# A change to a kernel

A Trainium2 kernel in raw Bass. Each change is traced through the code before it is run; then its result is given, and at the end why.

## The inputs

From the reference program:

~~~python
kernel_name = 'mk_adaln_attn_ffn_d1_seqx_r8_677b2c'
~~~

The reference program's inputs, by name, type and shape:

~~~text
x: float32 [32, 32, 512]
itok_B_0_7: int32 [32]
itok_B_2182_4065: int32 [32]
itok_Bx16_0_63: int32 [32, 16]
itok_B_207_1644: int32 [32]
_lenS: int32 [32]
L0_cond_W_sess: float32 [8, 32, 64]
L0_cond_b_sess: float32 [8, 64]
L0_cond_W2: float32 [64, 32]
L0_cond_b2: float32 [32]
L0_attn_w_down: float32 [128, 512]
L0_attn_b_down: float32 [128]
L0_attn_w_up: float32 [512, 128]
L0_attn_b_up: float32 [512]
L0_attn_gate1: float32 []
L0_attn_hy_in_w: float32 [552, 128]
L0_attn_hy_conv_w: float32 [288, 1, 7]
L0_attn_hy_conv_b: float32 [288]
L0_attn_hy_dt_bias: float32 [4]
L0_attn_hy_A_log: float32 [4]
L0_attn_hy_D: float32 [4]
L0_attn_hy_fcD_w: float32 [4, 256]
L0_attn_hy_norm_w: float32 [256]
L0_attn_hy_out_w: float32 [128, 256]
L0_cond2_Wq: float32 [4096, 512]
L0_cond2_Wk: float32 [1024, 512]
L0_cond2_Wv: float32 [1024, 512]
L0_cond2_Wo: float32 [512, 4096]
L0_cond2_q_norm_w: float32 [128]
L0_cond2_k_norm_w: float32 [128]
L0_cond2_k_cache: float32 [64, 32, 8, 128]
L0_cond2_v_cache: float32 [64, 32, 8, 128]
L0_ffn_Wq: float32 [64, 512]
L0_ffn_Wr: float32 [48, 64]
L0_ffn_aux_keys: float32 [128, 64]
L0_ffn_aux_values: float32 [128, 512]
L0_ffn_Wvd: float32 [32, 512]
L0_ffn_Wvu: float32 [512, 32]
L0_ffn_Wu1: float32 [128, 512]
L0_ffn_bu1: float32 [128]
L0_ffn_Wu2: float32 [1, 128]
L0_ffn_bu2: float32 [1]
L0_ffn_gate_w1: float32 []
L0_ffn_gate_bias: float32 []
L0_ffn_log_rel: float32 [128]
~~~

## The kernel

This version passes the check below. Parts that the changes do not touch are left out, as marked.

~~~python
from contextlib import ExitStack
import numpy as np
import concourse.bass as bass
from concourse import mybir
F32 = mybir.dt.float32
F16 = mybir.dt.float16
BF16 = mybir.dt.bfloat16
I32 = mybir.dt.int32
ACT = mybir.ActivationFunctionType
ALU = mybir.AluOpType
AXX = mybir.AxisListType.X
SP = mybir.EngineType.SP
ds = bass.ds
P = 128
B, S, HID = 32, 32, 512
TOK = B * S
HALF = TOK // 2
KC = HID // P
SESS, CHID = 8, 64
DM, DIN, DST, NH, DCONV = 128, 256, 16, 4, 7
PADL = S + DCONV - 1
D, HQ, HK = 128, 32, 8
REP = HQ // HK
PAGES, NPP = 64, 16
LC = NPP * S
LK = LC + S
BOT, RDIM, NSLOT, TOPK, VB = 64, 48, 128, 8, 32
SCALE = 1.0 / float(np.sqrt(D))
THETA = 10000.0
TILES = TOK // P
BPT = P // S
PACK_A = [
# ... lines 33 to 39 left out
PACK_B = [
    ("ident", P), ("iota", LC),
]
PACK_C = [
# ... lines 44 to 47 left out
def columns(pack):
    at, out = 0, {}
    for name, n in pack:
        out[name] = (at, n)
        at += n
    return out, at
COL_A, COLS_A = columns(PACK_A)
COL_B, COLS_B = columns(PACK_B)
COL_C, COLS_C = columns(PACK_C)
PI2_A, PI2_B = 6.28125, 0.0019350051879882812
PI2_C = float(2 * np.pi - PI2_A - PI2_B)
ROUND = 12582912.0
PI = 3.1415925
NEG = -1e30
EPS_HYDRA, EPS_QK = 1e-5, 1e-6
INTS = 4 * B
NPAIR = B // 2
NCHAIN = 44
KTILES, VTILES, QTILES = 16, 16, 16
WCOLS = 512
WTILES = 8
WSCALE = 256.0
QTURNS = 4
WSLOTS = [("wkT", n) for n in range(2)] + [("wvT", n) for n in range(2)] + [("wqT", n) for n in range(HK)]
UNITS = B * HK
def adaln_attention_ffn(nc, t):
    with ExitStack() as ctx:
        def sem(name):
            return ctx.enter_context(nc.semaphore(name))
        def sb(stack, name, shape, dt=F32):
            return stack.enter_context(nc.sbuf_tensor(name, shape, dt))
        psum = ctx.enter_context(nc.psum_tensor("psum", [P, 8, 512], F32))
        def bank(n):
            return psum[:, n, :]
# ... lines 82 to 92 left out
        with ExitStack() as c1:
# ... lines 94 to 96 left out
            with ExitStack() as s1:
# ... lines 98 to 115 left out
                with ExitStack() as st:
# ... lines 117 to 127 left out
                    E = sb(st, "E", [P, TILES * NH, S])
                    W12 = sb(st, "W12", [P, 2, TILES, S])
                    M = sb(st, "M", [P, TILES * NH, P])
# ... lines 131 to 133 left out
            with ExitStack() as st:
                KT = sb(st, "KT", [P, PAGES * HK * S])
# ... lines 136 to 157 left out
        with ExitStack() as st:
# ... lines 159 to 171 left out
            AV = sb(st, "AV", [NSLOT, VB])
# ... lines 173 to 187 left out
        def A(name, rows=P, lo=0):
            a, n = COL_A[name]
            return pka[lo:lo + rows, a:a + n]
        def G(name, rows=P, lo=0):
            a, n = COL_B[name]
            return pkb[lo:lo + rows, a:a + n]
        def C(name, rows=P, lo=0):
            a, n = COL_C[name]
            return pkc[lo:lo + rows, a:a + n]
# ... lines 197 to 207 left out
        s_u = sem("s_u")
        s_hd = sem("s_hd")
        s_pr, s_xp = sem("s_pr"), sem("s_xp")
        s_dtp, s_nv, s_ey = sem("s_dtp"), sem("s_nv"), sem("s_ey")
        s_zp, s_zs, s_cv, s_xs = sem("s_zp"), sem("s_zs"), sem("s_cv"), sem("s_xs")
        s_R, s_seg, s_E, s_GG, s_W = sem("s_R"), sem("s_seg"), sem("s_E"), sem("s_GG"), sem("s_W")
        s_xt, s_xe, s_T, s_M = sem("s_xt"), sem("s_xe"), sem("s_T"), sem("s_M")
        s_r, s_t, s_y, s_yz, s_ysq = sem("s_r"), sem("s_t"), sem("s_y"), sem("s_yz"), sem("s_ysq")
        s_ss0, s_rr, s_rb, s_hy = sem("s_ss0"), sem("s_rr"), sem("s_rb"), sem("s_hy")
        s_al, s_hf, s_up, s_x2 = sem("s_al"), sem("s_hf"), sem("s_up"), sem("s_x2")
        s_w, s_wh, s_wl = [sem("s_w0"), sem("s_w1")], sem("s_wh"), sem("s_wl")
        s_xh, s_xl, s_pkc = sem("s_xh"), sem("s_xl"), sem("s_pkc")
        s_pj, s_sq, s_ab, s_po, s_ss = sem("s_pj"), sem("s_sq"), sem("s_ab"), sem("s_po"), sem("s_ss")
        s_add, s_kr1, s_kr2, s_kb = sem("s_add"), sem("s_kr1"), sem("s_kr2"), sem("s_kb")
        s_kst, s_qst = sem("s_kst"), [sem("s_qst0"), sem("s_qst1")]
        s_s32, s_sl = sem("s_s32"), sem("s_sl")
        s_ve, s_vst = sem("s_ve"), [sem("s_vst0"), sem("s_vst1"), sem("s_vst2"), sem("s_vst3")]
        s_rms, s_rq = sem("s_rms"), sem("s_rq")
        s_KT, s_in, s_v = [sem(f"s_KT{n}") for n in range(4)], sem("s_in"), [sem("s_v0"), sem("s_v1")]
        s_kh, s_kl, s_qh, s_ql = sem("s_kh"), sem("s_kl"), sem("s_qh"), sem("s_ql")
        s_kc, s_msk = sem("s_kc"), sem("s_msk")
        s_sc, s_mx, s_nb, s_ex = sem("s_sc"), sem("s_mx"), sem("s_nb"), sem("s_ex")
        s_rc, s_pn, s_tp, s_pt, s_p4 = sem("s_rc"), sem("s_pn"), sem("s_tp"), sem("s_pt"), sem("s_p4")
        s_pv, s_ov, s_t4 = sem("s_pv"), sem("s_ov"), sem("s_t4")
        s_ost = [sem("s_ost0"), sem("s_ost1")]
        s_wo = [sem("s_wo0"), sem("s_wo1")]
        s_oin, s_oin2 = [sem("s_oin0"), sem("s_oin1")], [sem("s_oin20"), sem("s_oin21")]
        s_woh, s_wol, s_oh, s_ol, s_hg = sem("s_woh"), sem("s_wol"), sem("s_oh"), sem("s_ol"), sem("s_hg")
        s_hp, s_ht, s_htt, s_hT, s_bn = sem("s_hp"), sem("s_ht"), sem("s_htt"), sem("s_hT"), sem("s_bn")
        s_fp, s_fe, s_fa = sem("s_fp"), sem("s_fe"), sem("s_fa")
        s_rsp, s_rse, s_asp, s_ase = sem("s_rsp"), sem("s_rse"), sem("s_asp"), sem("s_ase")
# ... lines 239 to 243 left out
        block = ctx.enter_context(nc.Block())
        def after(eng, sem, value):
            if not isinstance(value, int) or value > 0:
                eng.wait_ge(sem, value)
        def page_number(eng, b, n):
            return eng.value_load(table[0:1, ds(NPP * b + n, 1)], min_val=0, max_val=PAGES - 1)
        def bc(ap, axis, shape):
            return ap.unsqueeze(axis).to_broadcast(shape)
        def score(j):
            return psum[:, 2 * (j % 2):2 * (j % 2) + 2, :].rearrange("p a n -> p (a n)")[:, 0:LK]
        def by_batch(ap):
            return ap.rearrange("p (b s) -> p b s", s=S)
        ko = [stage[:, 2 * h:2 * h + 2, :].rearrange("p a n -> p (a n)").rearrange("p (b g s) -> p b g s", g=HK, s=S)
              for h in range(2)]
        sqp = [[stage[:, n, :].bitcast(BF16).rearrange("p (l b r s) -> p l b r s", l=2, r=REP, s=S)[:, l] for l in range(2)]
               for n in range(2)]
        sq32 = [ab[:, 2, n, :] for n in range(2)]
        qor = [stage[:, 2 + n, :].rearrange("p (b r s) -> p b r s", r=REP, s=S) for n in range(2)]
        ksq = [vo[:, n, :] for n in range(2)]
        diag = [vo[:, 2 + n, :].rearrange("p (a c) -> p a c", c=P) for n in range(2)]
        def start_load(eng, b):
            eng.dma_start(qland[:, :], t["q_s"][ds(b, 1)].rearrange("a p n -> p (a n)")).then_inc(s_in, 16)
            eng.dma_start(kland[:, :], t["k_s"][ds(b, 1)].rearrange("a p n -> p (a n)")).then_inc(s_in, 16)
        def landed(par, h):
            return oland[:, par, B // 2 * h:B // 2 * (h + 1)].rearrange("p b (r s) -> p b r s", r=REP)
        def head_major(part, h):
            return part[:, :, HALF * h:HALF * h + HALF].rearrange("p r (b s) -> p b r s", s=S)
        def gather(eng, j, q):
            with eng.Fori(4 * q, 4 * q + 4) as p:
                sid = eng.value_load(ints[0:1, ds(2 * p + j, 1)], min_val=0, max_val=SESS - 1)
                eng.dma_start(wgat[S * j:S * j + S, ds(p, 1), CHID * j:CHID * j + CHID],
                              t["wsess"][ds(sid, 1), :, :].rearrange("a c h -> c a h")).then_inc(s_gather[q], 16)
        @block.sync
        def _(sp):
            sp.dma_start(ints[:, :], t["ints"]).then_inc(s_ids, 16)
            sp.dma_start(pka[:, :], t["packa"]).then_inc(s_pka, 16)
# ... lines 280 to 290 left out
            def load_weights(n):
                if n >= 2:
                    sp.wait_ge(s_wh, n - 1)
                    sp.wait_ge(s_wl, n - 1)
                name, at = WSLOTS[n]
                sp.dma_start(wland[:, n % 2], t[name].rearrange("(k p) n -> p k n", p=P)[:, :, WCOLS * at:WCOLS * at + WCOLS]).then_inc(s_w[n % 2], 16)
# ... lines 297 to 300 left out
            for h in range(2):
                sp.wait_ge(s_po, 12 + 4 * h)
                for q in range(2):
                    done = s_kst if h == 0 else s_qst[q]
                    sp.dma_start(kv[:, 16 * h + 8 * q:16 * h + 8 * q + 8, :],
                                 ko[h][:, 8 * q:8 * q + 8].rearrange("p b g s -> p b (g s)")).then_inc(done, 16)
            for n in range(VTILES):
                s0, m = n // TILES, n % TILES
# ... lines 309 to 321 left out
            def load_keys(b):
                after(sp, s_ql, 3 * b)
                start_load(sp, b)
            def load_values(b, par):
                numbers = nc.values_load_multi_w_load_instructions(table[0:1, ds(NPP * b, NPP)], engines=(SP,),
                                                                 min_val=0, max_val=PAGES - 1)[1]
                after(sp, s_pv, 8 * b - 8)
                sp.dma_start(vring[0:S, par, BPT, :], t["v_s"][ds(S * b, S), :]).then_inc(s_v[par], 16)
                for n, page in enumerate(numbers):
                    sp.dma_start(vring[S * (n % BPT):S * (n % BPT) + S, par, n // BPT, :],
                                 pages[ds(page, 1)].rearrange("a s n -> s (a n)")).then_inc(s_v[par], 16)
            def store(b, par):
                sp.wait_ge(s_ov, 8 * b + 8)
                sp.dma_start(t["o_s"][ds(b, 1)].rearrange("a p n -> p (a n)"), oring[:, par, :]).then_inc(s_ost[par], 16)
            sp.wait_ge(s_pj, KTILES + VTILES + QTURNS * QTILES)
            sp.wait_ge(s_ss, KTILES + 16)
            for n in range(4):
                sp.wait_ge(s_vst[n], 16 * VTILES // 4)
            load_values(0, 0)
            sp.wait_ge(s_po, KTILES + QTURNS * QTILES)
            sp.wait_ge(s_qst[0], 16 * (HK + 1))
            sp.wait_ge(s_qst[1], 16 * (HK + 1))
# ... lines 344 to 353 left out
            def load_output_weights(g):
                sp.dma_start(wolands[g % 2],
                             t["woT"][REP * D * g:REP * D * (g + 1), :].rearrange("(h p) n -> p h n", p=P)).then_inc(s_wo[g % 2], 16)
            def load_outputs(g, lo, hi, done):
                sp.dma_start(oland[:, g % 2, lo:hi, :], ov[:, lo:hi, P * g:P * g + P]).then_inc(done[g % 2], 16)
            sp.wait_ge(s_kc, NPP * B)
            load_output_weights(0)
# ... lines 361 to 386 left out
        def _(pool):
# ... lines 388 to 392 left out
            pool.wait_ge(s_xT, 16)
            with pool.Fori(0, 2) as h:
                for k in range(KC):
                    pool.wait_ge(s_cT, KC * h + k + 1)
# ... lines 397 to 405 left out
            pool.memset(M[:, :, :], 0.0).then_inc(s_hz, 1)
            with pool.Fori(0, 2) as i:
                pool.wait_ge(s_W, 16 * i + 16)
                pool.wait_ge(s_seg, 2 * i + 2)
                w4 = bc(W12[:, 1], 2, [P, TILES, NH, S])
                d4 = bc(dtd[:, 1].rearrange("p (a h) -> p a h", h=NH), 3, [P, TILES, NH, S])
                pool.tensor_tensor(T12[:, 1].rearrange("p (a h) s -> p a h s", h=NH), w4, d4, ALU.mult).then_inc(s_T, 1)
                pool.wait_ge(s_T, 3 * i + 2)
                pool.tensor_tensor(T12[:, 0], T12[:, 0], T12[:, 1], ALU.add).then_inc(s_T, 1)
            for n in range(2 * KC):
                h, k = n // KC, n % KC
                sl = slice(HALF * h, HALF * h + HALF)
                pool.wait_ge(s_xh, n + 1)
                pool.tensor_tensor(x16[:, 1, k, sl], x2T[:, k, sl], x16[:, 0, k, sl], ALU.subtract).then_inc(s_xl, 1)
            for n in range(KTILES):
                pool.wait_ge(s_ab, n + 1)
                pool.tensor_tensor(ab[:, n % 3, 0, :], ab[:, n % 3, 0, :], ab[:, n % 3, 1, :], ALU.add).then_inc(s_add, 1)
            def pool_queries(i, pages=False):
                for n in range(QTILES):
                    m, r = n // 4, n % 4
                    if r == 0:
                        pool.wait_ge(s_qst[m % 2], 32 * i + 16 * (m // 2 + 1))
                    pool.wait_ge(s_ab, KTILES + QTILES * i + n + 1)
                    pool.tensor_tensor(qor[m % 2][:, :, r, :], by_batch(ab[:, n % 2, 0, :]),
                                       by_batch(ab[:, n % 2, 1, :]), ALU.add).then_inc(s_po, 1)
                    if pages:
                        pc = QTILES * i + n
                        pool.wait_ge(s_kh, pc + 1)
                        pool.tensor_tensor(K16[:, ds(2 * pc, 2), 1, :], vo[:, n % 4, :].rearrange("p (a n) -> p a n", a=2),
                                           K16[:, ds(2 * pc, 2), 0, :], ALU.subtract).then_inc(s_kl, 1)
            with pool.Fori(0, 2) as i:
                pool_queries(i, pages=True)
            pool_queries(2)
            pool_queries(3)
            def normalise(n, slot):
                pool.wait_ge(s_rc, n + 1)
                pool.sem_inc(s_seen, 1)
                pool.tensor_scalar(prob[:, slot, :], prob[:, slot, :], ri[:, slot:slot + 1], 1.0,
                                   ALU.mult, ALU.mult).then_inc(s_pn, 1)
            def split_queries(b, par, part):
                if part == 0:
                    pool.wait_ge(s_qh, 2 * b + 2)
                if part < 2:
                    half = slice(HQ * S // 2 * part, HQ * S // 2 * (part + 1))
                    pool.tensor_tensor(q16[:, par, 1, half], qland[:, half], q16[:, par, 0, half], ALU.subtract).then_inc(s_ql, 1)
                else:
                    pool.tensor_tensor(kring16[:, par, NPP, 1, :], kland[:, :], kring16[:, par, NPP, 0, :],
                                       ALU.subtract).then_inc(s_ql, 1)
            for part in range(3):
                split_queries(0, 0, part)
            normalise(0, 0)
            normalise(1, 1)
            def pool_turn(i):
                for j in range(16):
                    n = 16 * i + j
                    if not (isinstance(i, int) and n + 2 >= UNITS):
                        normalise(n + 2, (j + 2) % 4)
                    b = j // 8 + 1
                    if j % 8 in (1, 2, 3) and not (isinstance(i, int) and 2 * i + b >= B):
                        split_queries(2 * i + b, b % 2, j % 8 - 1)
# ... lines 466 to 472 left out
        def _(act):
# ... lines 474 to 483 left out
            with act.Fori(0, 2) as h:
# ... lines 485 to 494 left out
                act.activation(xmid[:, :].rearrange("p (s b) -> p b s", b=B)[:, ds(16 * h, 16), :],
                               by_batch(bank(6)), ACT.Gelu, bias=A("bdown")).then_inc(s_xm, 1)
            def split_weights(n, par):
                par %= 2
                act.wait_ge(s_w[par], 8 * n + 16 - 8 * par)
                after(act, s_pj, WTILES * (n - 1))
                act.activation(w16[:, par, 0], wland[:, par], ACT.Copy, scale=WSCALE).then_inc(s_wh, 1)
            act.wait_ge(s_hz, 4)
            with act.Fori(0, 2) as i:
                for n, (dst, c) in enumerate([(bcpad, None), (xpad, 0), (xpad, 1)]):
                    for h in range(2):
                        act.wait_ge(s_pr, 6 * i + 2 * n + h + 1)
                        src = bank(2 * n + h)[0:3 * DST] if c is None else bank(2 * n + h)
                        out = bcpad[:, 16 * h:16 * h + 16, DCONV - 1:] if c is None else \
                            xpad[:, c, 16 * h:16 * h + 16, DCONV - 1:]
                        act.activation(out, by_batch(src), ACT.Copy).then_inc(s_xp, 1)
                act.wait_ge(s_nv, i + 1)
                act.activation(dtv[:, 2, :], dtv[:, 1, :], ACT.Exp).then_inc(s_ey, 1)
# ... lines 513 to 520 left out
                for h in range(2):
                    act.wait_ge(s_seg, 2 * i + h + 1)
                    act.activation(E[:, 16 * h:16 * h + 16, :], by_batch(bank(h)), ACT.Exp).then_inc(s_E, 1)
                for c in range(2):
                    act.wait_ge(s_cv, 3 * i + c + 2)
# ... lines 526 to 542 left out
            def key_rms(n):
                act.wait_ge(s_ss, n + 1)
                act.activation(kms[:, n, :], bank(6 + n % 2)[:, 0:4], ACT.Sqrt, bias=eps_qk[:, :]).then_inc(s_kr1, 1)
            for n in range(KTILES):
                act.wait_ge(s_pj, n + 1)
                if n >= 2:
                    act.wait_ge(s_ss, n - 1)
                act.activation(ksq[n % 2], bank(n % 4), ACT.Square, scale=1 / WSCALE).then_inc(s_sq, 1)
                if n % WTILES == 1:
                    split_weights(n // WTILES + 1, n // WTILES + 1)
                if n >= 1:
                    key_rms(n - 1)
            key_rms(KTILES - 1)
            act.wait_ge(s_ss, KTILES)
            act.wait_ge(s_kb, KTILES)
            for n in range(VTILES):
# ... lines 559 to 561 left out
                act.activation(vo[:, n % 4, :], bank(n % 4), ACT.Copy, scale=1 / WSCALE).then_inc(s_ve, 1)
                if n % WTILES == 1:
                    split_weights(3 + n // WTILES, 3 + n // WTILES)
            act.wait_ge(s_kst, 32)
            def load_pages(pc, at):
                act.wait_ge(s_kl, pc + 1)
                act.dma_start(vo[:, at % 4, :].rearrange("p (a n) -> p a n", a=2),
                              t["kcT"].rearrange("d a g s -> d a (g s)")[:, ds(2 * pc, 2)]).then_inc(s_KT[at % 4], 16)
            def act_queries(i, pages=False):
                if pages:
                    for n in range(3):
                        load_pages(QTILES * i + n, n)
                for n in range(QTILES):
                    m, r = n // 4, n % 4
                    act.wait_ge(s_pj, KTILES + VTILES + QTILES * i + n + 1)
                    act.wait_ge(s_sl, QTILES * i + n + 1)
                    act.activation(sq32[n % 2], bank(n % 4), ACT.Square, scale=1 / WSCALE).then_inc(s_s32, 1)
                    if r == 0:
                        act.wait_ge(s_ss, KTILES + 4 * i + m - 1)
                    act.activation(sqp[m % 2][0][:, :, r, :], by_batch(bank(n % 4)), ACT.Square, scale=1 / WSCALE).then_inc(s_sq, 1)
                    slot = 4 + 2 * i + n // WTILES
                    if n % WTILES == 1 and not (isinstance(i, int) and slot == len(WSLOTS) - 1):
                        split_weights(slot + 1, n // WTILES + 1)
                    if pages:
                        pc = QTILES * i + n
                        act.wait_ge(s_KT[n % 4], 64 * i + 16 * (n // 4) + 16)
                        act.activation(K16[:, ds(2 * pc, 2), 0, :], vo[:, n % 4, :].rearrange("p (a n) -> p a n", a=2),
                                       ACT.Copy).then_inc(s_kh, 1)
                        if n + 3 < QTILES:
                            load_pages(pc + 3, n + 3)
            for n in range(4):
                act.wait_ge(s_vst[n], 16 * VTILES // 4)
            act.sem_inc(s_kl, 4)
            act.sem_inc(s_sl, 2)
            with act.Fori(0, 2) as i:
                act_queries(i, pages=True)
            act_queries(2)
            act_queries(3)
            act.wait_ge(s_ss, KTILES + 16)
            act.activation(rq[:, :], bank(7)[:, 0:B * HK], ACT.Sqrt, bias=eps_qk[:, :]).then_inc(s_rms, 1)
            def exponentials(n, col, slot):
                act.wait_ge(s_nb, n + 1)
                act.activation(prob[:, slot, :], prob[:, slot, :], ACT.Exp, bias=nb[:, slot:slot + 1],
                               scale=rq[:, col], accum_out=rs[:, slot:slot + 1]).then_inc(s_ex, 1)
            def split_queries(b, par):
                act.wait_ge(s_in, 32 * b + 32)
                after(act, s_sc, 8 * b - 8)
                act.activation(q16[:, par, 0, :], qland[:, :], ACT.Copy).then_inc(s_qh, 1)
            def split_new_keys(b, par):
                act.activation(kring16[:, par, NPP, 0, :], kland[:, :], ACT.Copy).then_inc(s_qh, 1)
            act.wait_ge(s_ab, KTILES + QTURNS * QTILES)
            act.wait_ge(s_qst[0], 16 * (HK + 1))
            act.wait_ge(s_qst[1], 16 * (HK + 1))
# ... lines 615 to 620 left out
            def act_turn(i):
                for j in range(16):
# ... lines 623 to 625 left out
                    act.activation(pT4[:, j % 2, :], bank(6 + (j + 1) % 2)[0:S, P:2 * P], ACT.Copy).then_inc(s_p4, 1)
                    if not (isinstance(i, int) and n + 2 >= UNITS):
                        exponentials(n + 2, ds(n + 2, 1) if not isinstance(i, int) else slice(n + 2, n + 3), (j + 2) % 4)
                    if not (isinstance(i, int) and n == 0):
                        jj = (j - 1) % 16
                        act.wait_ge(s_pv, n)
# ... lines 632 to 692 left out
        def _(dve):
            done = [0]
            def prep(ins):
                done[0] += 1
                ins.then_inc(s_prep, 1)
                dve.wait_ge(s_prep, done[0])
            dve.wait_ge(s_ids, 16)
            prep(dve.tensor_copy(intf[:, :], ints[:, :]))
# ... lines 701 to 708 left out
            done[0] += 2 + KC
            dve.wait_ge(s_prep, done[0])
            dve.wait_ge(s_bias, 1)
            for j in range(2):
                dve.tensor_copy(bias1[CHID * j:CHID * j + CHID, :], bank(7)[CHID * j:CHID * j + CHID, j:B:2]).then_inc(s_prep, 1)
            done[0] += 2
            dve.wait_ge(s_prep, done[0])
            prep(dve.tensor_tensor(by_batch(ang[:, :]), bc(intf[:, 3 * B:4 * B], 2, [P, B, S]),
                                   bc(A("srow"), 1, [P, B, S]), ALU.add))
# ... lines 718 to 736 left out
            def rope_tables():
                for n in range(4):
                    sine = n % 2
                    dve.wait_ge(s_sin, 2 - sine)
                    dve.tensor_scalar(tabs[:, n, :], turns[:, 1 - sine, :], A("qnw") if n < 2 else A("knw"),
                                      A("sign") if sine else 1 / WSCALE, ALU.mult, ALU.mult).then_inc(s_tab, 1)
            for h in range(2):
                for p in range(8):
# ... lines 745 to 751 left out
                for k in range(KC):
                    dve.wait_ge(s_co, 8 * KC * h + 7 * KC + k + 1)
                    out = condT[:, k, HALF * h:HALF * h + HALF].rearrange("p (b s) -> p b s", s=S)
                    dve.tensor_tensor(out, by_batch(bank(2 + k)), bc(A("b2"), 1, [P, 16, S]), ALU.add).then_inc(s_ca, 1)
                    dve.wait_ge(s_ca, KC * h + k + 1)
                    dve.tensor_tensor(out, out, bc(tmask[:, k, 16 * h:16 * h + 16], 2, [P, 16, S]),
                                      ALU.mult).then_inc(s_cT, 1)
            def split_weights(n, par):
                par %= 2
                dve.wait_ge(s_wh, n + 1)
                dve.scalar_tensor_tensor(out=w16[:, par, 1], in0=wland[:, par], scalar=WSCALE, in1=w16[:, par, 0],
                                         op0=ALU.mult, op1=ALU.subtract).then_inc(s_wl, 1)
            dve.wait_ge(s_xm, 2)
            dve.tensor_copy(u[:, :], xmid[:, :]).then_inc(s_u, 1)
# ... lines 766 to 769 left out
                def step(ins):
                    steps[0] += 1
                    ins.then_inc(s_hd, 1)
                    dve.wait_ge(s_hd, NCHAIN * i + steps[0])
# ... lines 774 to 778 left out
                def convolve(src, w, dst):
                    out = dst.rearrange("p (a s) -> p a s", s=S)
                    step(dve.tensor_scalar(out, src[:, :, 0:S], w[:, 0:1], None, ALU.mult))
                    for k in range(1, DCONV):
                        ins = dve.scalar_tensor_tensor(out=out, in0=src[:, :, k:k + S], scalar=w[:, k:k + 1],
                                                       in1=out, op0=ALU.mult, op1=ALU.add)
                        if k < DCONV - 1:
                            step(ins)
                    ins.then_inc(s_cv, 1)
# ... lines 788 to 871 left out
            def rotate(tile, slot, h, tab):
                sl = slice(HALF * h, HALF * h + HALF)
                dve.tensor_tensor(ab[:, slot, 0, :], tile, tabs[:, tab, sl], ALU.mult).then_inc(s_ab0, 1)
                dve.tensor_tensor(ab[0:64, slot, 1, :], tile[64:P], tabs[64:P, tab + 1, sl], ALU.mult).then_inc(s_ab0, 1)
                dve.tensor_tensor(ab[64:P, slot, 1, :], tile[0:64], tabs[0:64, tab + 1, sl], ALU.mult).then_inc(s_ab, 1)
            def key_diagonal(n):
                dve.wait_ge(s_kr1, n + 1)
                prep(dve.reciprocal(kms[:, n, :], kms[:, n, :]))
                if n >= 2:
                    dve.wait_ge(s_kb, n - 1)
                dve.tensor_tensor(diag[n % 2], bc(G("ident"), 1, [P, 4, P]), bc(kms[:, n, :], 2, [P, 4, P]),
                                  ALU.mult).then_inc(s_kr2, 1)
            def normalise_key(n):
                h, g = n // 4 % 2, 4 * (n // 8) + n % 4
                dve.wait_ge(s_add, n + 1)
                dve.wait_ge(s_kb, n + 1)
                dve.tensor_tensor(ko[h][:, :, g, :], by_batch(ab[:, n % 3, 0, :]), by_batch(bank(4 + n % 2)),
                                  ALU.mult).then_inc(s_po, 1)
            for n in range(KTILES + 2):
                if n < KTILES:
                    dve.wait_ge(s_sq, n + 1)
                    if n >= 3:
                        dve.wait_ge(s_po, n - 2)
                    rotate(bank(n % 4), n % 3, n // 4 % 2, 2)
                    if n % WTILES == 1:
                        split_weights(n // WTILES + 1, n // WTILES + 1)
                if 1 <= n <= KTILES:
                    key_diagonal(n - 1)
                if n >= 2:
                    normalise_key(n - 2)
            for n in range(2):
                split_weights(3 + n, 3 + n)
            def copy_page(par, n, page):
                dve.tensor_copy(kring[:, par, n, :], KT[:, ds(page * (HK * S), HK * S)]).then_inc(s_kc, 1)
            def dve_queries(i):
                for n in range(QTILES):
                    dve.wait_ge(s_sq, KTILES + QTILES * i + n + 1)
                    dve.wait_ge(s_po, KTILES + QTILES * i + n - 1)
                    rotate(bank(n % 4), n % 2, n // 4 % 2, 0)
                    m, r = n // 4, n % 4
                    if r == 0:
                        dve.wait_ge(s_ss, KTILES + 4 * i + m - 1)
                    dve.tensor_tensor(sqp[m % 2][1][:, :, r, :], by_batch(sq32[n % 2]), sqp[m % 2][0][:, :, r, :],
                                      ALU.subtract).then_inc(s_sl, 1)
                    slot = 4 + 2 * i + n // WTILES
                    if n % WTILES == 1 and not (isinstance(i, int) and slot == len(WSLOTS) - 1):
                        split_weights(slot + 1, n // WTILES + 1)
                    if isinstance(i, int) and n >= QTILES - 6:
                        if n == QTILES - 6:
                            dve.wait_ge(s_pj, KTILES + VTILES + QTURNS * QTILES - 8)
                            dve.wait_ge(s_ids, 32)
                            dve.wait_ge(s_kl, PAGES // 2 + 4)
                        for c in range([0, 3, 6, 9, 12, 14][n - QTILES + 6], [3, 6, 9, 12, 14, 16][n - QTILES + 6]):
                            copy_page(0, c, page_number(dve, 0, c))
            with dve.Fori(0, QTURNS - 1) as i:
                dve_queries(i)
            dve_queries(QTURNS - 1)
            dve.wait_ge(s_rms, 1)
            prep(dve.reciprocal(rq[:, :], rq[:, :]))
            prep(dve.tensor_scalar(nrq[:, :], rq[:, :], -SCALE, None, ALU.mult))
            dve.tensor_scalar(rq[:, :], rq[:, :], SCALE, None, ALU.mult).then_inc(s_rq, 1)
            def cached_mask(b):
                dve.tensor_scalar(mask[:, 0:LC], G("iota"), b, NEG, ALU.is_ge, ALU.mult).then_inc(s_msk, 1)
            def col(tensor, n):
                return tensor[:, n:n + 1] if isinstance(n, int) else tensor[:, ds(n, 1)]
            def masked_max(n, b, j):
                slot = j % 4
                if j % 8 == 0:
                    after(dve, s_mx, n)
                    cached_mask(col(intf, 3 * B + b))
                    dve.wait_ge(s_msk, b + 2)
                dve.wait_ge(s_sc, n + 1)
                after(dve, s_tp, n - 3)
                dve.sem_inc(s_seen, 1)
                dve.tensor_tensor_reduce(out=prob[:, slot, :], in0=score(j), in1=mask[:, :], scale=1.0,
                                         scalar=-3e38, op0=ALU.add, op1=ALU.max,
                                         accum_out=mx[:, slot:slot + 1]).then_inc(s_mx, 1)
            def exponent_bias(n, j):
                slot = j % 4
                dve.wait_ge(s_mx, n + 1)
                dve.tensor_tensor(nb[:, slot:slot + 1], mx[:, slot:slot + 1], col(nrq, n), ALU.mult).then_inc(s_nb, 1)
            def inverse(n, j):
                dve.wait_ge(s_ex, n + 1)
                dve.reciprocal(ri[:, j % 4:j % 4 + 1], rs[:, j % 4:j % 4 + 1]).then_inc(s_rc, 1)
# ... lines 956 to 996 left out
            for g in range(HK):
                par = g % 2
                dve.wait_ge(s_woh, g + 1)
                dve.scalar_tensor_tensor(out=wo16[:, par, 1], in0=wolands[par], scalar=WSCALE, in1=wo16[:, par, 0],
                                         op0=ALU.mult, op1=ALU.subtract).then_inc(s_wol, 1)
                for h in range(2):
                    dve.wait_ge(s_oh, 2 * g + h + 1)
                    dve.tensor_tensor(head_major(o16[:, par, 1], h), landed(par, h), head_major(o16[:, par, 0], h),
                                      ALU.subtract).then_inc(s_ol, 1)
            for n in range(TILES + 1):
                if n < TILES:
# ... lines 1008 to 1063 left out
        def _(pe):
            pe.wait_ge(s_masks, 1)
            pe.matmul(bank(7)[:, 0:B], lhsT=A("bsess", SESS), rhs=onehot[:, :], start=True, stop=True).then_inc(s_bias, 1)
            for j in range(2):
                pe.wait_ge(s_x, 32)
            def encoder_out(n, p):
                pe.wait_ge(s_g1, n + 1)
                for k in range(KC):
                    pe.matmul(bank(2 + k)[:, 2 * S * p:2 * S * p + 2 * S], lhsT=hbuf[:, p % 2, P * k:P * k + P],
                              rhs=A("w2"), start=True, stop=True).then_inc(s_co, 1)
            def encoder_half(h):
                for p in range(8):
# ... lines 1076 to 1079 left out
                    pe.matmul(bank(p % 2), lhsT=wst[:, p % 2, :], rhs=xc[:, ds(n, 1), :].rearrange("p a n -> p (a n)"),
                              start=True, stop=True).then_inc(s_h1, 1)
                    if p >= 1:
                        encoder_out(n - 1, p - 1)
# ... lines 1084 to 1092 left out
            with pe.Fori(0, 2) as i:
                pe.wait_ge(s_u, i + 1)
                for n, w in enumerate([A("bcw"), A("xw")[:, 0:P], A("xw")[:, P:DIN]]):
                    rows = w.shape[1]
                    for h in range(2):
                        pe.matmul(bank(2 * n + h)[0:rows], lhsT=w, rhs=u[:, HALF * h:HALF * h + HALF],
                                  start=True, stop=True).then_inc(s_pr, 1)
                    if n == 0:
                        for m in range(TILES):
# ... lines 1102 to 1104 left out
                for n in range(4):
                    pe.wait_ge(s_xp, 6 * i + n + 3)
                    c, h = n // 2, n % 2
                    pe.matmul(bank(2 + n), lhsT=A("zw")[:, P * c:P * c + P], rhs=u[:, HALF * h:HALF * h + HALF],
                              start=True, stop=True).then_inc(s_zp, 1)
                pe.wait_ge(s_R, 2 * i + 2)
                pe.wait_ge(s_xp, 6 * i + 2)
# ... lines 1112 to 1165 left out
            for n in range(2 * KC):
                h, k = n // KC, n % KC
                pe.matmul(bank(n), lhsT=A("wup")[:, P * k:P * k + P],
                          rhs=u[:, :].rearrange("p (s b) -> p b s", b=B)[:, 16 * h:16 * h + 16, :],
                          start=True, stop=True).then_inc(s_up, 1)
            def project(out, operands):
                for k in range(KC):
                    for a, b in ((0, 0), (0, 1), (1, 0)):
                        lhsT, rhs = operands(k, a, b)
                        mm = pe.matmul(out, lhsT=lhsT, rhs=rhs, start=(k == 0 and a + b == 0), stop=(k == KC - 1 and a == 1))
                mm.then_inc(s_pj, 1)
            def next_weights(n):
                pe.wait_ge(s_wh, n + 1)
                pe.wait_ge(s_wl, n + 1)
            def key_squares(n):
                pe.wait_ge(s_sq, n + 1)
                if n >= 2:
                    pe.wait_ge(s_kr1, n - 1)
                for c in range(4):
                    mm = pe.matmul(bank(6 + n % 2)[:, c:c + 1], lhsT=ksq[n % 2][:, P * c:P * c + P], rhs=mean_d[:, :],
                                   start=True, stop=True)
                mm.then_inc(s_ss, 1)
            def spread_key_scale(n):
                pe.wait_ge(s_kr2, n + 1)
                if n >= 2:
                    pe.wait_ge(s_po, n - 1)
                pe.matmul(bank(4 + n % 2), lhsT=ones[:, :], rhs=diag[n % 2].rearrange("p a c -> p (a c)"),
                          start=True, stop=True).then_inc(s_kb, 1)
            for n in range(KTILES):
                h, c = n // 4 % 2, P * (n % 4)
# ... lines 1196 to 1199 left out
                if n >= 4:
                    pe.wait_ge(s_sq, n - 3)
                    pe.wait_ge(s_ab, n - 3)
                project(bank(n % 4), lambda k, a, b: (w16[:, n // WTILES, a, k, c:c + P],
# ... lines 1204 to 1208 left out
            key_squares(KTILES - 1)
            spread_key_scale(KTILES - 2)
            spread_key_scale(KTILES - 1)
            for n in range(VTILES):
                m = n % TILES
                if n % WTILES == 0:
                    next_weights(2 + n // WTILES)
                if n < 4:
                    pe.wait_ge(s_sq, KTILES - 3 + n)
                    pe.wait_ge(s_ab, KTILES - 3 + n)
                else:
                    pe.wait_ge(s_ve, n - 3)
                project(bank(n % 4), lambda k, a, b: (x16[:, a, k, P * m:P * m + P], w16[:, n // WTILES, b, k, :]))
            pe.wait_ge(s_ve, VTILES)
            pe.wait_ge(s_kr1, KTILES)
            def query_squares(i, m, part):
                h = m % 2
                if part == 0:
                    pe.wait_ge(s_sl, QTILES * i + 4 * m + 6)
                for b in range(4 * part, 4 * part + 4):
                    c = 2 * i + (HK * (16 * h + b) + m // 2)
                    for l in range(2):
                        mm = pe.matmul(bank(7)[:, c:c + 1] if isinstance(i, int) else bank(7)[:, ds(c, 1)],
                                       lhsT=sqp[h][l][:, b].rearrange("p r s -> p (r s)"), rhs=mean16[:, :],
                                       start=l == 0, stop=l == 1)
                if part == 3:
                    mm.then_inc(s_ss, 1)
            def pe_queries(i):
                for n in range(QTILES):
                    sl, m = n // WTILES, n // 4
                    h, c = m % 2, P * (n % 4)
                    if n % WTILES == 0:
                        next_weights(4 + 2 * i + sl)
                    pe.wait_ge(s_sq, KTILES + QTILES * i + n - 3)
                    pe.wait_ge(s_ab, KTILES + QTILES * i + n - 3)
                    project(bank(n % 4), lambda k, a, b: (w16[:, sl, a, k, c:c + P], x16[:, b, k, HALF * h:HALF * h + HALF]))
                    if m > 0:
                        query_squares(i, m - 1, n % 4)
                    elif not isinstance(i, int) or i > 0:
                        query_squares(i - 1, 3, n % 4)
            pe_queries(0)
            with pe.Fori(1, QTURNS - 1) as i:
                pe_queries(i)
            pe_queries(QTURNS - 1)
            for part in range(4):
                query_squares(QTURNS - 1, 3, part)
            def scores(n, b, j):
                par, g = j // 8 % 2, j % 8
                turn = b // 2 if isinstance(b, int) else None
                if g == 0:
                    pe.wait_ge(s_ql, 3 * b + 3)
                    pe.wait_ge(s_kc, NPP * b + NPP)
                after(pe, s_mx, n - 1)
                s = score(j)
                for m, (a, l) in enumerate(((0, 0), (0, 1), (1, 0))):
                    q = q16[:, par, a, P * g:P * g + P]
                    pe.matmul(s[:, 0:LC].rearrange("p (a c) -> p a c", c=S), lhsT=q,
                              rhs=kring16[:, par, 0:NPP, l, S * g:S * g + S], start=m == 0, stop=m == 2)
                    mm = pe.matmul(s[:, LC:LK], lhsT=q, rhs=kring16[:, par, NPP, l, S * g:S * g + S], start=m == 0, stop=m == 2)
                mm.then_inc(s_sc, 1)
            def transposes(n, j):
                slot = j % 4
                pe.wait_ge(s_pn, n + 1)
                after(pe, s_pt, n - 1)
                after(pe, s_ov, n - 2)
                pe.transpose(bank(6 + (j + 1) % 2)[0:S, P:2 * P], prob[:, slot, LC:LK], G("ident")).then_inc(s_t4, 1)
                for c in range(BPT):
                    mm = pe.transpose(bank(4 + j % 2)[:, P * c:P * c + P], prob[:, slot, P * c:P * c + P], G("ident"))
                mm.then_inc(s_tp, 1)
            def weighted(n, b, j, last=False):
                par, g = j // 8 % 2, j % 8
                if g == 0:
                    per = 16 * (NPP + 1)
                    pe.wait_ge(s_v[par], per * (b // 2) + per if isinstance(b, int) else (per // 2) * b + per - (per // 2) * par)
                pe.wait_ge(s_pt, n + 1)
                pe.wait_ge(s_p4, n + 2 if not last else n + 1)
                o = bank(6 + j % 2)[:, 0:P]
                for c in range(BPT):
                    pe.matmul(o, lhsT=vring[:, par, c, D * g:D * g + D], rhs=pT[:, j % 2, P * c:P * c + P],
                              start=(c == 0), stop=False)
                pe.matmul(o, lhsT=vring[0:S, par, BPT, D * g:D * g + D], rhs=pT4[:, j % 2, :],
                          start=False, stop=True).then_inc(s_pv, 1)
            for n in range(3):
                scores(n, 0, n)
            def pe_turn(i):
                for j in range(16):
                    n = 16 * i + j
                    first = isinstance(i, int) and n == 0
                    transposes(n, j)
                    if not (isinstance(i, int) and n + 3 >= UNITS):
                        scores(n + 3, 2 * i + (j + 3) // 8, j + 3)
                    if not first:
                        jj = (j - 1) % 16
                        weighted(n - 1, 2 * i + jj // 8 if j > 0 else 2 * i - 1, jj)
# ... lines 1303 to 1309 left out
            def turn_tokens(n):
                pe.wait_ge(s_ht, n + 1)
                for k in range(KC):
                    mm = pe.transpose(bank(n)[:, P * k:P * k + P], htok[:, n, P * k:P * k + P], G("ident"))
                mm.then_inc(s_htt, 1)
# ... lines 1315 to 1340 left out
            pe.wait_ge(s_hT, TILES)
            pe.matmul(bank(4)[0:RDIM, 0:NSLOT], lhsT=C("fwr", BOT), rhs=C("fkeys", BOT), start=True, stop=True).then_inc(s_fp, 1)
            for k in range(KC):
                mm = pe.matmul(bank(5)[:, 0:VB], lhsT=C("fval")[:, NSLOT * k:NSLOT * k + NSLOT], rhs=C("fwvd")[:, VB * k:VB * k + VB],
# ... lines 1345 to 1351 left out
            for h in range(2):
                pe.wait_ge(s_fe, 3 + h)
                pe.matmul(bank(2 + h)[0:RDIM], lhsT=C("fwr", BOT), rhs=queryT[:, HALF * h:HALF * h + HALF],
                          start=True, stop=True).then_inc(s_fp, 1)
            for h in range(2):
                for k in range(KC):
# ... lines 1358 to 1377 left out
            pe.wait_ge(s_lv, 1)
            pe.matmul(bank(7)[:, 0:1], lhsT=ones[:, :], rhs=lsum[:, 0:1], start=True, stop=True).then_inc(s_mean, 1)
            for m in range(2):
                for n in range(4):
# ... lines 1382 to 1385 left out
            for h in range(2):
                pe.wait_ge(s_wte, h + 1)
                pe.matmul(bank(h)[0:VB], lhsT=AV[:, :], rhs=wTs[:, HALF * h:HALF * h + HALF], start=True, stop=True).then_inc(s_ax, 1)
            pe.wait_ge(s_axe, 2)
            pe.wait_ge(s_ga, 1)
            for n in range(2 * KC):
# ... lines 1392 to 1394 left out
                pe.matmul(bank(4 + n % 4), lhsT=C("fwvu", VB)[:, P * m:P * m + P], rhs=auxT[:, HALF * h:HALF * h + HALF],
                          start=True, stop=True).then_inc(s_fo, 1)
def kernel(x, itok_B_0_7, itok_B_2182_4065, itok_Bx16_0_63, itok_B_207_1644, _lenS, L0_cond_W_sess, L0_cond_b_sess,
           L0_cond_W2, L0_cond_b2, L0_attn_w_down, L0_attn_b_down, L0_attn_w_up, L0_attn_b_up, L0_attn_gate1,
# ... lines 1399 to 1406 left out
    def rows(a):
        a = np.asarray(a)
        return a.reshape(-1, P, a.shape[1]).transpose(1, 0, 2).reshape(P, -1)
    def every(a):
        a = np.asarray(a).reshape(1, -1)
        return np.broadcast_to(a, (P, a.shape[1]))
    def pack(cols, total, parts):
        out = np.zeros((P, total), f)
        for name, (at, n) in cols.items():
            a = np.asarray(parts[name])
            assert a.shape[1] == n, (name, a.shape, n)
            out[:a.shape[0], at:at + n] = a
        return out
# ... lines 1420 to 1424 left out
    def spread(a):
        out = np.zeros((3 * DST, a.shape[1]), f)
        out[0:DST], out[2 * DST:] = a[0:DST], a[DST:]
        return out
# ... lines 1429 to 1431 left out
    parts_a = {
# ... lines 1433 to 1436 left out
        "invf": np.tile(1.0 / THETA ** (np.arange(0, D, 2, dtype=f) / D), 2)[:, None],
# ... lines 1438 to 1474 left out
    t = {k: nc.dram_tensor(f"in_{k}", v.shape, mybir.dt.from_np(v.dtype), kind="ExternalInput").ap() for k, v in ins.items()}
    for k, shape in (("q_s", (B, D, HQ * S)), ("k_s", (B, D, HK * S)), ("v_s", (TOK, HK * D)), ("o_s", (B, D, HQ * S))):
        t[k] = nc.dram_tensor(k, shape, F32, kind="Internal").ap()
    t["out"] = nc.dram_tensor("out", (HID, TOK), F32, kind="ExternalOutput").ap()
# ... lines 1479 to 1482 left out
~~~

## The check

Each version is built for the chip and then run in the instruction-level simulator with its race detector on. The run must end, and the outputs must be finite and agree with the reference within bounds. A version can fail by a data race, a semaphore race, a deadlock, NaN or inf, wrong values, a read of memory that it has not written, or a refusal by the build. The simulator fills memory that was never written with NaN and refuses most reads of bytes that still belong to an earlier tile.

## Change 1, to the kernel above

~~~diff
--- before.py
+++ after.py
@@ -261,6 +261,12 @@
         qor = [stage[:, 2 + n, :].rearrange("p (b r s) -> p b r s", r=REP, s=S) for n in range(2)]
         ksq = [vo[:, n, :] for n in range(2)]
         diag = [vo[:, 2 + n, :].rearrange("p (a c) -> p a c", c=P) for n in range(2)]
+        def low_squares(eng, i, n):
+            m, r = n // 4, n % 4
+            if r == 0:
+                eng.wait_ge(s_ss, KTILES + 4 * i + m - 1)
+            eng.tensor_tensor(sqp[m % 2][1][:, :, r, :], by_batch(sq32[n % 2]), sqp[m % 2][0][:, :, r, :],
+                              ALU.subtract).then_inc(s_sl, 1)
         def start_load(eng, b):
             eng.dma_start(qland[:, :], t["q_s"][ds(b, 1)].rearrange("a p n -> p (a n)")).then_inc(s_in, 16)
             eng.dma_start(kland[:, :], t["k_s"][ds(b, 1)].rearrange("a p n -> p (a n)")).then_inc(s_in, 16)
@@ -422,6 +428,9 @@
                 pool.tensor_tensor(ab[:, n % 3, 0, :], ab[:, n % 3, 0, :], ab[:, n % 3, 1, :], ALU.add).then_inc(s_add, 1)
             def pool_queries(i, pages=False):
                 for n in range(QTILES):
+                    if not pages:
+                        pool.wait_ge(s_sq, KTILES + QTILES * i + n + 1)
+                        low_squares(pool, i, n)
                     m, r = n // 4, n % 4
                     if r == 0:
                         pool.wait_ge(s_qst[m % 2], 32 * i + 16 * (m // 2 + 1))
@@ -903,16 +912,13 @@
                 split_weights(3 + n, 3 + n)
             def copy_page(par, n, page):
                 dve.tensor_copy(kring[:, par, n, :], KT[:, ds(page * (HK * S), HK * S)]).then_inc(s_kc, 1)
-            def dve_queries(i):
+            def dve_queries(i, pages=False):
                 for n in range(QTILES):
                     dve.wait_ge(s_sq, KTILES + QTILES * i + n + 1)
                     dve.wait_ge(s_po, KTILES + QTILES * i + n - 1)
                     rotate(bank(n % 4), n % 2, n // 4 % 2, 0)
-                    m, r = n // 4, n % 4
-                    if r == 0:
-                        dve.wait_ge(s_ss, KTILES + 4 * i + m - 1)
-                    dve.tensor_tensor(sqp[m % 2][1][:, :, r, :], by_batch(sq32[n % 2]), sqp[m % 2][0][:, :, r, :],
-                                      ALU.subtract).then_inc(s_sl, 1)
+                    if pages:
+                        low_squares(dve, i, n)
                     slot = 4 + 2 * i + n // WTILES
                     if n % WTILES == 1 and not (isinstance(i, int) and slot == len(WSLOTS) - 1):
                         split_weights(slot + 1, n // WTILES + 1)
@@ -923,9 +929,10 @@
                             dve.wait_ge(s_kl, PAGES // 2 + 4)
                         for c in range([0, 3, 6, 9, 12, 14][n - QTILES + 6], [3, 6, 9, 12, 14, 16][n - QTILES + 6]):
                             copy_page(0, c, page_number(dve, 0, c))
-            with dve.Fori(0, QTURNS - 1) as i:
-                dve_queries(i)
-            dve_queries(QTURNS - 1)
+            with dve.Fori(0, 2) as i:
+                dve_queries(i, pages=True)
+            dve_queries(2)
+            dve_queries(3)
             dve.wait_ge(s_rms, 1)
             prep(dve.reciprocal(rq[:, :], rq[:, :]))
             prep(dve.tensor_scalar(nrq[:, :], rq[:, :], -SCALE, None, ALU.mult))
~~~

### Trace

1. The diff, hunk by hunk.
- Hunk 1 adds `low_squares(eng, i, n)`. It reads `sq32[n % 2]` (in `ab[:, 2]`) and `sqp[m % 2][0]`, writes `sqp[m % 2][1]` (in `stage`), waits on `s_ss` and increments `s_sl`.
- Hunk 2: `pool_queries` without pages (turns 2 and 3) waits on `s_sq` and calls `low_squares(pool, i, n)` before its add.
- Hunk 3: `dve_queries` gets `pages=False` and calls `low_squares(dve, i, n)` only with pages.
- Hunk 4: the DVE loop `Fori(0, QTURNS - 1)` plus one call becomes `Fori(0, 2)` with pages, then `dve_queries(2)` and `dve_queries(3)`. The value `i` in turn 2 becomes a Python integer.

2. Operands of the Pool form. Inputs and output are `stage` and `ab`, both SBUF views. The output is BF16, the inputs are F32 and BF16, and the operation is a `tensor_tensor` subtract. No PSUM operand appears; the Trainium skill's GPSIMD page rules out PSUM. `bank(n % 4)` is read by Act and DVE and not by the moved line. Does Pool read `sq32` and the high part after they are written? Act writes `sq32` (`s_s32`) and then `sqp[..][0]` with `then_inc(s_sq, 1)`. Pool waits for `KTILES + QTILES * i + n + 1`, the same value that DVE used. Act is a strict FIFO engine by the skill's tensor page, and the passing version orders the `sq32` read by this same increment value. The access keeps its bytes and its guard value.

3. Write after read on `sqp[m % 2][1]`. At turn 2, n = 0, the wait is `s_ss >= 16 + 8 + 0 - 1 = 23`, seven query groups, the last being turn 1, m = 2. That group read `sqp[0]`, which is the half to be rewritten. At n = 4, 24 covers turn 1, m = 3, the reader of `sqp[1]`. The last trip, turn 3, m = 3, waits for 30, fourteen groups, ending with turn 3, m = 1. This closes with the `s_ss` line inside `low_squares`.

4. Can Pool doing the subtract before the add form a cycle? Number tiles T = 16i + n. Pool's subtract T needs Act's square T. Act T needs `s_sl >= T + 1`, and with the offset from `act.sem_inc(s_sl, 2)` that is T - 1 subtracts, through T - 2. DVE rotate T waits `s_po >= 16 + T - 1`, adds through T - 2. PE T needs squares and rotates through T - 4. Group m on PE waits `s_sl >= 16i + 4m + 6`, subtracts through 4m + 3, and is issued beside tile 4m + 4. Pool's subtract 4m + 8 needs that group. Every edge points to a lower tile or to an earlier stage of the same tile, so this part alone makes progress.

5. Hand-over of `s_sl` from DVE to Pool. DVE makes subtracts 0 to 31; Pool starts with 32. Is subtract 31 ordered before 32? Pool's last add of turn 1 waits `s_ab >= 48`, which is rotate 31; DVE's subtract 31 comes after it. Pool then waits `s_sq >= 49`, Act's square 32, and Act waited for `s_sl >= 33`, i.e. 2 + 31, subtracts 0 to 30. `s_ss >= 23` rests on the turn 1, m = 2 wait `s_sl >= 30`, subtracts through 27. `s_kh >= 32` is Act's copy before square 32. None covers subtract 31.
Act at T = 33 waits `s_sl >= 34` before overwriting `sq32[1]`, which subtract 31 reads. The value 34 can be 2 + 31 + Pool's 32nd-index increment, with DVE's 31 still open. That is an unordered pair of increments against a wait, possible by ordering, though DVE would usually be earlier in time.

6. What does the integer `i = 2` alter in `dve_queries`? First `slot = 4 + 2 * 2 + n // 8` is 8 or 9, and `len(WSLOTS) - 1` is 11, so `split_weights(9, 1)` and `split_weights(10, 2)` run as before. Act already issued turn 2 with an integer and emits the matching `s_wh` increments. The weights close.

7. The other test on the type is `if isinstance(i, int) and n >= QTILES - 6:`. Before the change only turn 3 met it. Now turn 2 meets it at n = 10. At n == 10 DVE issues `dve.wait_ge(s_pj, KTILES + VTILES + QTURNS * QTILES - 8)`, which is 16 + 16 + 64 - 8 = 88. `s_pj` is incremented once per `project`: 32 for keys and values, then one per query tile. The value 88 therefore needs query tiles 0 to 55, up to turn 3, n = 7.

8. How far can PE go while DVE stands at that wait? DVE has issued rotates through T = 32 + 10 = 42, so `s_ab` ends at 16 + 43 = 59. PE's tile T waits `s_ab >= KTILES + QTILES * i + n - 3`, i.e. 13 + T. T = 46 needs 59 and is allowed; T = 47 needs 60 and is not. So `s_pj` cannot exceed 32 + 47 = 79. DVE waits for 88, PE waits for rotate 43 on DVE. No other printed line increments `s_ab` than the third instruction of `rotate` on DVE.

9. Is the block possibly bypassed? The `Fori` value is not an integer for turns 0 and 1, but `dve_queries(2)` is a literal call, and the added `pages` argument does not gate the page block. In turn 3 the same wait at T = 58 allows PE up to T = 62, so 88 is reached there; that explains why the old single integer call ran. The cycle in turn 2 holds on every schedule.

10. Had the wait been met, `copy_page` would also run twice: 32 increments of `s_kc` before the first batch instead of 16, shifting `s_kc >= NPP * b + NPP`. This lies behind the stop and is not reached.

11. Weighing. The `s_sl` hand-over at tile 32 is earlier in program order, but depends on how the orders of two engines are judged. The DVE wait for 88 against a ceiling of 79 is certain whatever the timing. The forecast is that the run stops with DVE and PE waiting on each other in turn 2, with a semaphore race on `s_sl` as the alternative report.

Verdict before the run: it deadlocks (chance of passing: 2 in 100).

### Result

The version failed with a semaphore race.

~~~text
SemaphoreRace: Pool (I-1901) increments semaphore 179:s_sl from 34 to 35 and is not ordered after PE (I-12818)'s wait for it >= 34, which can be met by DVE (I-4789) (incremented it to 34) and also by this update: on hardware the wait may pass after either.
~~~

## Trying a fix

Step 5 found this hand-over. PE's 34 is `query_squares` for turn 1, m = 3 (16 + 12 + 6); DVE's subtract 31 makes 34, Pool's subtract 32 makes 35. Pool must first wait for 34. Steps 7 to 9 give a second fault: the page block belongs to turn 3 only.

~~~diff
--- before.py
+++ after.py
@@ -445,4 +445,5 @@
             with pool.Fori(0, 2) as i:
                 pool_queries(i, pages=True)
+            pool.wait_ge(s_sl, 2 * QTILES + 2)
             pool_queries(2)
             pool_queries(3)
@@ -923,5 +924,5 @@
                     if n % WTILES == 1 and not (isinstance(i, int) and slot == len(WSLOTS) - 1):
                         split_weights(slot + 1, n // WTILES + 1)
-                    if isinstance(i, int) and n >= QTILES - 6:
+                    if isinstance(i, int) and i == QTURNS - 1 and n >= QTILES - 6:
                         if n == QTILES - 6:
                             dve.wait_ge(s_pj, KTILES + VTILES + QTURNS * QTILES - 8)
~~~

The count 34 is Act's 2 plus DVE's 32, so every Pool increment follows all that the waits of PE and Act up to 34 count. DVE's subtract 31 needs no Pool work of turn 2, so the new wait closes no cycle. With the page block in turn 3 alone, 88 is reachable and `s_kc` gets 16 increments. What remains is a left-out line that leaned on DVE making the late subtracts. Chance of passing: 88 in 100.

The patched version passed the check.

The pass confirms the two edits together: the `s_sl` race is gone and the run ends. It does not test the page-block edit alone, and the patched version was not run on a chip. The wait for 34 cures the hand-over, because Pool's first increment now follows DVE's 32nd. It gives up only the chance of Pool's subtract 32 running before DVE's subtract 31; Pool still makes the subtracts of turns 2 and 3.

## Why change 1 failed

An increment that a wait did not count is safe when it is ordered after the wait, or after the increments that the wait counted. Before the change DVE made each subtract, so its queue put a later increment behind the earlier ones. Pool's waits for `s_sq` >= 49 and `s_ss` >= 23 give neither order: the second ends with the query group of turn 1, m = 2.

The second rule is that a wait must be reachable without any output that the waiting engine makes only after it. The page block's wait for 88 can be met in turn 3 and not in turn 2; the `Fori` value had kept it out of turn 2.

A chip can be harmed, by the code: if Pool finishes first, PE may read row r = 3 of `sqp[1][1]` before DVE writes it. That order was not run on a chip.

The trace in hindsight. Step 5 found the shared counter and showed that nothing orders subtract 31 before 32, but it tested the count only against Act's wait for 34 at tile 33. It never tried PE's `pe.wait_ge(s_sl, QTILES * i + 4 * m + 6)` at i = 1, m = 3, though the step had already used that formula for 30. Act's wait is open to the same mix.

Step 11 went wrong in the ranking. It treated the hand-over as a matter of how the two engines' orders are judged and put a later stop above it. The missing order exists on every schedule, and the checker reported it although DVE did increment to 34 first. Tile 32 also comes before the DVE block at tile 42.

The second fault, in steps 7 to 9, recounts correctly: a wait for 88 against a ceiling of 79. The failing run did not reach it, so that deadlock was never seen in a run. The patched version removes it with `i == QTURNS - 1`, which also removes the doubled `s_kc` increments of step 10.

To carry over. When part of a counted series moves to another engine but keeps its semaphore, take every wait near the hand-over on every engine, and check that the new engine's first increment is ordered after it or after the increments that it counted. A missing order of this kind outranks a later deadlock, whatever the likely timing.
